# A change to a kernel

A Trainium2 kernel in Tile for eight cores. Each change is traced through the code before it is run; then its result is given, and at the end why.

## The inputs

From the reference program:

~~~python
kernel_name = 'mk_early_fusion_d1_tok_img768_r4_2d7279'
~~~

The reference program's inputs, by name, type and shape, before any split over the cores:

~~~text
x: bfloat16 [32, 3, 224, 224]
txt: bfloat16 [32, 77, 192]
L0_tok_W: bfloat16 [192, 768]
L0_tok_b: bfloat16 [192]
L0_ffn_fc1_w: bfloat16 [768, 192]
L0_ffn_fc1_b: bfloat16 [768]
L0_ffn_fc2_w: bfloat16 [192, 768]
L0_ffn_fc2_b: bfloat16 [192]
L0_ffn_gate_pair: bfloat16 [6, 2, 192]
L0_ffn_atom_in_w: bfloat16 [5, 768, 192]
L0_ffn_atom_in_b: bfloat16 [5, 768]
L0_ffn_atom_out_w: bfloat16 [5, 192, 768]
L0_ffn_atom_out_b: bfloat16 [5, 192]
L0_ffn_balance_bias: bfloat16 [6, 2]
~~~

## The kernel

This version passes the check below.

~~~python
from concourse import mybir, bass
from concourse.libnrt import PhysicalAddress, get_dma_mask_from_physical, logical_to_physical_core_id
BF = mybir.dt.bfloat16
F32 = mybir.dt.float32
ALU = mybir.AluOpType
AF = mybir.ActivationFunctionType
AX = mybir.AxisListType
EPS = 1e-5
NEG = -30000.0
SC = 1.0 / (192.0 ** 0.5)
ROWS = ("core_a", "core_b", "hbm")
def input_shard_spec():
    return {
        "x": (ROWS, None, None, None),
        "txt": (ROWS, None, None),
        "L0_ffn_atom_in_w": (None, ROWS, None),
        "L0_ffn_atom_in_b": (None, ROWS),
        "L0_ffn_atom_out_w": (None, None, ROWS),
    }
def kernel(tc, ins, outs):
    nc = tc.nc
    x, txt, out = ins["x"], ins["txt"], outs[0]
    tokW, tokb = ins["L0_tok_W"], ins["L0_tok_b"]
    fc1w, fc1b = ins["L0_ffn_fc1_w"], ins["L0_ffn_fc1_b"]
    fc2w, fc2b = ins["L0_ffn_fc2_w"], ins["L0_ffn_fc2_b"]
    gate, ainw, ainb = ins["L0_ffn_gate_pair"], ins["L0_ffn_atom_in_w"], ins["L0_ffn_atom_in_b"]
    aoutw, aoutb, balb = ins["L0_ffn_atom_out_w"], ins["L0_ffn_atom_out_b"], ins["L0_ffn_balance_bias"]
    land2 = nc.dram_tensor("land_t", [8, 68, 192], BF)
    GROUPS = [list(range(8))]
    with (
        tc.sbuf_pool(name="sb", bufs=1) as sb,
        tc.sbuf_pool(name="wk", bufs=3) as wk,
        tc.psum_pool(name="ps", bufs=8) as pp,
    ):
        def psum(shape, dtype=F32):
            return pp.tile(shape, dtype, name="pst", tag="ps")
        V, A, G, T = nc.vector, nc.scalar, nc.gpsimd, nc.tensor
        lands = [sb.tile([128, 8, 2, 192], BF, name=f"land{b}") for b in range(4)]
        PE, ACT, DVE, POOL, SP = mybir.EngineType.PE, mybir.EngineType.Activation, mybir.EngineType.DVE, mybir.EngineType.Pool, mybir.EngineType.SP
        ones = sb.tile([128, 128], BF, name="ones")
        V.memset(ones[:], 1.0)
        ident = sb.tile([128, 128], BF, name="ident")
        V.memset(ident[:], 0.0)
        wsb = sb.tile([96, 2, 2048], BF, name="wsb")
        xc = sb.tile([48, 4, 96], BF, name="xc")
        txtb = sb.tile([125, 2, 192], BF, name="txtb")
        xs = sb.tile([112, 2, 4096], BF, name="xs")
        h_t2 = sb.tile([128, 192], BF, name="h_t2")
        gt = sb.tile([24, 2, 192], BF, name="gt")
        bb = sb.tile([24, 2], BF, name="bb")
        ain_s = sb.tile([96, 992], BF, name="ain_s")
        aout_s = sb.tile([96, 992], BF, name="aout_s")
        ainT = sb.tile([97, 992], BF, name="ainT")
        aoutT = sb.tile([97, 5, 192], BF, name="aoutT")
        fc1s = sb.tile([128, 1184], BF, name="fc1s")
        fc2s = sb.tile([96, 2, 768], BF, name="fc2s")
        fc1T = sb.tile([97, 2, 768], BF, name="fc1T")
        fc2T = sb.tile([128, 6, 192], BF, name="fc2T")
        b2bc = sb.tile([128, 192], BF, name="b2bc")
        V.memset(xs[:, :, 3136:4096], 0.0)
        nc.sync.dma_start(out=wsb[:, :, 0:768], in_=tokW.rearrange("(k p) f -> p k f", p=96))
        for c in range(3):
            nc.scalar.dma_start(out=xc[16 * c:16 * c + 16], in_=x[:, c, 0:16, 0:96].rearrange("b p w -> p b w"))
        def load_x(b):
            q, h = b // 2, b % 2
            for c in range(3):
                nc.sync.dma_start(
                    out=xs[64 * h + 16 * c:64 * h + 16 * c + 16, q, 0:3136].rearrange("p (h w) -> p h w", w=224),
                    in_=x[b, c].rearrange("(h p) w -> p h w", p=16))
        G.affine_select(out=ident[:], in_=ident[:], pattern=[[-1, 128]], compare_op=ALU.not_equal, fill=1.0, base=0, channel_multiplier=1)
        load_x(0)
        load_x(1)
        for h in range(2):
            nc.gpsimd.dma_start(out=txtb[64 * h:64 * h + 60], in_=txt[h:4:2, 0:60, :].rearrange("b t d -> t b d"))
        for h in range(2):
            nc.gpsimd.dma_start(out=txtb[64 * h + 60:64 * h + 61], in_=tokb[None, None, :].to_broadcast([1, 2, 192]))
        load_x(2)
        load_x(3)
        nc.sync.dma_start(out=h_t2[:], in_=txt[:, 45:77, :])
        nc.sync.dma_start(out=gt[:], in_=gate[None].to_broadcast([4, 6, 2, 192]))
        nc.sync.dma_start(out=bb[:], in_=balb[None].to_broadcast([4, 6, 2]))
        nc.sync.dma_start(out=fc1s[:, 0:1152], in_=fc1w.rearrange("(p i) d -> p (i d)", i=6))
        nc.sync.dma_start(out=fc2s[:], in_=fc2w.rearrange("(k p) h -> p k h", p=96))
        nc.sync.dma_start(out=fc1T[96:97, 1, :].rearrange("o (i p) -> o i p", i=6), in_=fc1b[None].rearrange("o (p i) -> o i p", i=6))
        nc.sync.dma_start(out=b2bc[:], in_=fc2b[None].to_broadcast([128, 192]))
        nc.sync.dma_start(out=ain_s[:, 0:960].rearrange("p (a d) -> p a d", a=5), in_=ainw.rearrange("a h d -> h a d"))
        nc.sync.dma_start(out=aout_s[:, 0:960].rearrange("p (a d) -> p a d", a=10), in_=aoutw.rearrange("a (k p) h -> p (a k) h", p=96))
        G.memset(ainT[96:97, :], 0.0)
        nc.sync.dma_start(out=ainT[96:97, 0:960].rearrange("p (a k d) -> p a k d", a=5, k=2)[:, :, 1, :], in_=ainb[None])
        nc.sync.dma_start(out=aoutT[96:97], in_=aoutb[None])
        V.memset(wsb[:].rearrange("p k (a f) -> p k a f", a=2)[:, :, :, 768:1024].bitcast(F32), 0.0)
        for k in range(2):
            V.tensor_copy(wsb[:, k, 1024:1792], wsb[:, k, 0:768])
        e0 = sb.tile([128, 128], BF, name="e0")
        V.memset(e0[:], 0.0)
        for h in range(2):
            G.affine_select(out=e0[:], in_=e0[:], pattern=[[0, 128]], compare_op=ALU.not_equal, fill=1.0, base=-60 - 64 * h, channel_multiplier=1)
        zero = sb.tile([128, 128], BF, name="zero")
        V.memset(zero[:], 0.0)
        mR = sb.tile([128, 128], BF, name="mR")
        G.affine_select(out=mR[:], in_=zero[:], pattern=[[-1, 128]], compare_op=ALU.is_ge, fill=NEG, base=0, channel_multiplier=1)
        def sub_mask(name, P, blk, nb, lo=0):
            t = sb.tile([P, P], BF, name=name)
            G.affine_select(out=t[:].rearrange("p (b n) -> p b n", b=nb), in_=mR[0:P, 0:P].rearrange("p (b n) -> p b n", b=nb),
                            pattern=[[blk, nb], [0, blk]], compare_op=ALU.is_ge, fill=NEG, base=blk - 1, channel_multiplier=-1)
            if lo:
                G.memset(t[:].rearrange("p (b n) -> p b n", b=nb)[:, :, 0:lo], NEG)
            return t
        mRc = sub_mask("mRc", 24, 6, 4)
        e1 = sb.tile([128, 128], BF, name="e1")
        V.memset(e1[:], 0.0)
        for h in range(2):
            G.affine_select(out=e1[:, 68:128], in_=e1[:, 68:128], pattern=[[1, 60]], compare_op=ALU.not_equal, fill=1.0, base=64 * h, channel_multiplier=-1)
            G.affine_select(out=e1[:, 0:68], in_=e1[:, 0:68], pattern=[[0, 68]], compare_op=ALU.not_equal, fill=1.0, base=-60 - 64 * h, channel_multiplier=1)
        mR2 = sub_mask("mR2", 128, 32, 4, 15)
        gsend = sb.tile([128, 4, 24], BF, name="gsend")
        V.memset(gsend[:], 0.0)
        hid = sb.tile([97, 384], BF, name="hid")
        yv = [sb.tile([128, 2, 224], BF, name=f"yv{b}") for b in range(4)]
        yvt = sb.tile([128, 224], BF, name="yvt")
        yvc = sb.tile([24, 194], BF, name="yvc")
        for b in range(4):
            V.memset(yv[b][:, :, 192:224], 0.0)
        V.memset(yvt[:, 192:224], 0.0)
        y2s = [sb.tile([128, 2, 224], BF, name=f"y2s{b}") for b in range(4)]
        y2st = sb.tile([128, 224], BF, name="y2st")
        for t in y2s:
            V.memset(t[:, :, 192:224], 0.0)
        V.memset(y2st[:, 192:224], 0.0)
        V.memset(ain_s[:, 960:992], 0.0)
        V.memset(aout_s[:, 960:992], 0.0)
        V.memset(fc1s[:, 1152:1184], 0.0)
        V.memset(ainT[0:96, 960:992], 0.0)
        y2T = [sb.tile([97, 2, 256], BF, name=f"y2T{b}") for b in range(4)]
        y2Tt = sb.tile([97, 2, 68], BF, name="y2Tt")
        sel = sb.tile([128, 68], BF, name="sel")
        G.tensor_copy(sel[:].rearrange("p (b n) -> p b n", b=4), ident[:].rearrange("p (b n) -> p b n", b=4)[:, :, 15:32])
        pl = sb.tile([128, 8, 2, 192], BF, name="pl")
        parts = sb.tile([128, 2, 192], BF, name="parts")
        ev = sb.tile([128, 4, 8, 24], BF, name="ev")
        WT = sb.tile([128, 16, 192], BF, name="WT")
        warm_in = sb.tile([128, 2], F32, name="warm_in")
        V.memset(warm_in[:], 0.0)
        nh = sb.tile([128, 2], F32, name="nh")
        V.memset(nh[:], -0.5)
        ph = sb.tile([128, 2], F32, name="ph")
        V.memset(ph[:], 0.5)
        def ln_rstd(srcs, P, n):
            st = wk.tile([128, n, 6], F32, name=f"st{n}")
            mv = wk.tile([128, n, 2], F32, name=f"mv{n}")
            rs = wk.tile([128, n, 1], F32, name=f"rs{n}")
            for j in range(n):
                V.bn_stats(st[:P, j], srcs[j])
            for j in range(n):
                V.bn_aggr(mv[:P, j], st[:P, j])
            V.tensor_scalar(rs[:P], mv[:P, :, 1:2], EPS, None, ALU.add)
            G.tensor_tensor(rs[:P], rs[:P], nh[:P, 0:n, None], ALU.pow)
            return mv, rs
        def normalize(dst, src, mv, rs, j, P):
            V.tensor_scalar(dst, src, mv[:P, j, 0:1], rs[:P, j], ALU.subtract, ALU.mult)
        def rowmax_neg(src, dst):
            V.tensor_reduce(dst, src, AX.X, ALU.max, negate=True)
        def warm():
            w = psum([128, 512])
            for _ in range(8):
                T.matmul(w[:].rearrange("p (a b) -> p a b", a=4), lhsT=ones[:], rhs=ones[:, None, :].to_broadcast([128, 4, 128]), start=True, stop=True)
            for t in (parts[:].rearrange("p a b -> p (a b)").rearrange("p (a b) -> p a b", b=128), pl[:].rearrange("p r a b -> p (r a b)").rearrange("p (a b) -> p a b", b=128)):
                A.copy(t, zero[:, None, :].to_broadcast([128, t.shape[1], 128]))
            A.activation(warm_in[:, 1:2], warm_in[:, 0:1], AF.Exp)
        def w_tok():
            for g in range(4):
                pw_ps = psum([128, 4, 192], BF)
                for u in range(4):
                    pw = 4 * g + u
                    for k in range(2):
                        T.transpose(pw_ps[:, u, 96 * k:96 * k + 96], wsb[:, k, pw:pw + 2033:16], ident[0:96, 0:96])
                (V.tensor_copy if g % 2 == 0 else A.copy)(WT[:, 4 * g:4 * g + 4, :], pw_ps[:])
        def w_fc1(k):
            p1 = psum([128, 6, 128], BF)
            for i in range(6):
                o = 192 * i + 96 * k
                T.transpose(p1[:, i, :], fc1s[:, o:o + 128], ident[:])
            A.copy(fc1T[0:96, k, :], p1[0:96].rearrange("p i c -> p (i c)"))
        def w_fc2(i0):
            p2 = psum([128, 3, 192], BF)
            for i in range(3):
                for k in range(2):
                    T.transpose(p2[:, i, 96 * k:96 * k + 96], fc2s[:, k, i0 + i:768:6], ident[0:96, 0:96])
            A.copy(fc2T[:, i0:i0 + 3, :], p2[:])
        def w_ain():
            p = psum([128, 10, 96], BF)
            for a in range(10):
                T.transpose(p[:, a, :], ain_s[:, 96 * a:96 * a + 128], ident[0:96, 0:96])
            A.copy(ainT[0:96, 0:960].rearrange("p (a d) -> p a d", a=10), p[0:96])
        def w_aout():
            p = psum([128, 10, 96], BF)
            for a in range(10):
                T.transpose(p[:, a, :], aout_s[:, 96 * a:96 * a + 128], ident[0:96, 0:96])
            A.copy(aoutT[0:96].rearrange("p a (k d) -> p (a k) d", k=2), p[0:96])
        C = {}
        def cls_tok():
            hp = psum([24, 192])
            for pw in range(16):
                T.matmul(hp[:], lhsT=xc[:, :, pw:96:16], rhs=WT[0:48, pw, :], start=(pw == 0), stop=False)
            T.matmul(hp[:], lhsT=e0[0:61, 0:24], rhs=txtb[0:61, 0, :], start=False, stop=True)
            hs_ = sb.tile([24, 192], F32, name="hc")
            V.tensor_copy(hs_[:], hp[:])
            C["ln"] = ln_rstd([hs_[:]], 24, 1)
            C["hs"] = hs_
        def cls_n():
            mv, rs = C["ln"]
            normalize(yvc[:, 0:192], C["hs"][:], mv, rs, 0, 24)
        def cls_gates():
            sq = sb.tile([24, 4], F32, name="sqc")
            junk = sb.tile([24, 192], F32, name="junkc")
            bd = sb.tile([24, 1], F32, name="bdc")
            V.scalar_tensor_tensor(junk[:], gt[:, 0, :], 1.0, gt[:, 0, :], ALU.mult, ALU.mult, accum_out=sq[:, 0:1])
            V.scalar_tensor_tensor(junk[:], gt[:, 1, :], 1.0, gt[:, 1, :], ALU.mult, ALU.mult, accum_out=sq[:, 1:2])
            G.tensor_tensor(sq[:, 0:2], sq[:, 0:2], ph[0:24, 0:2], ALU.pow)
            V.tensor_scalar(sq[:, 0:2], sq[:, 0:2], 1e-12, None, ALU.max)
            V.reciprocal(sq[:, 0:2], sq[:, 0:2])
            V.tensor_tensor(bd[:], bb[:, 0:1], bb[:, 1:2], ALU.subtract)
            C["sq"], C["junk"], C["bd"] = sq, junk, bd
            G.memset(hid[96:97], 0.125)
            for t in y2T + [y2Tt]:
                G.memset(t[96:97, 1, :], 1.0)
        def hot(n):
            w = psum([128, 512])
            for _ in range(n):
                T.matmul(w[:].rearrange("p (a b) -> p a b", a=4), lhsT=ones[:], rhs=ones[:, None, :].to_broadcast([128, 4, 128]), start=True, stop=True)
        def cls_T():
            pt = psum([96, 2, 24], BF)
            for k in range(2):
                T.transpose(pt[:, k, :], yvc[:, 96 * k:96 * k + 96], ident[0:24, 0:24])
            C["yT"] = sb.tile([96, 2, 24], BF, name="yTc")
            V.tensor_copy(C["yT"][:], pt[:])
        def cls_S():
            s = psum([24, 24])
            for k in range(2):
                T.matmul(s[:], lhsT=C["yT"][:, k, :], rhs=C["yT"][:, k, :], start=(k == 0), stop=False)
            T.matmul(s[:], lhsT=ident[0:24, 0:24], rhs=mRc[:], start=False, stop=True)
            nm = sb.tile([24, 1], F32, name="nmc")
            rowmax_neg(s[:], nm[:])
            V.tensor_scalar(nm[:], nm[:], SC, None, ALU.mult)
            C["s"], C["nm"] = s, nm
        def cls_E():
            C["P"] = sb.tile([24, 24], BF, name="Pc")
            C["rs"] = sb.tile([24, 1], F32, name="rsc")
            A.activation(C["P"][:], C["s"][:], AF.Exp, bias=C["nm"][:], scale=SC, accum_out=C["rs"][:])
        def cls_PT():
            pt = psum([24, 24], BF)
            T.transpose(pt[:], C["P"][:], ident[0:24, 0:24])
            C["PT"] = sb.tile([24, 24], BF, name="PTc")
            V.tensor_copy(C["PT"][:], pt[:])
            V.reciprocal(C["rs"][:], C["rs"][:])
        def cls_P():
            pv = psum([24, 192])
            T.matmul(pv[:], lhsT=C["PT"][:], rhs=yvc[:, 0:192], start=True, stop=True)
            h2 = sb.tile([24, 192], F32, name="h2c")
            V.scalar_tensor_tensor(h2[:], pv[:], C["rs"][:], C["hs"][:], ALU.mult, ALU.add)
            C["h2"] = h2
            C["ln"] = ln_rstd([h2[:]], 24, 1)
            C["h2b"] = sb.tile([24, 192], BF, name="h2cb")
            G.tensor_copy(C["h2b"][:], h2[:])
        def cls_n2():
            mv, rs = C["ln"]
            yf = sb.tile([24, 192], F32, name="yfc")
            normalize(yf[:], C["h2"][:], mv, rs, 0, 24)
            yx = sb.tile([24, 2, 98], BF, name="yxc")
            G.memset(yx[:, 1, 96:97], 1.0)
            G.memset(yx[:, 1, 97:98], 0.0)
            G.tensor_copy(yx[:, :, 0:96], yf[:].rearrange("p (k f) -> p k f", k=2))
            sq, junk = C["sq"], C["junk"]
            V.scalar_tensor_tensor(junk[:], yf[:], 1.0, yf[:], ALU.mult, ALU.mult, accum_out=sq[:, 2:3])
            G.tensor_tensor(sq[:, 2:3], sq[:, 2:3], ph[0:24, 0:1], ALU.pow)
            C["yx"], C["yf"] = yx, yf
        def cls_dots():
            dt = sb.tile([24, 2], F32, name="dtc")
            for r in range(2):
                V.scalar_tensor_tensor(C["junk"][:], C["yf"][:], 1.0, gt[:, r, :], ALU.mult, ALU.mult, accum_out=dt[:, r:r + 1])
            C["dt"] = dt
        def cls_g1():
            sq, dt = C["sq"], C["dt"]
            V.tensor_scalar(sq[:, 2:3], sq[:, 2:3], 1e-12, None, ALU.max)
            V.reciprocal(sq[:, 3:4], sq[:, 2:3])
            V.scalar_tensor_tensor(dt[:], dt[:], sq[:, 3:4], sq[:, 0:2], ALU.mult, ALU.mult)
            d = sb.tile([24, 4], F32, name="ddc")
            V.scalar_tensor_tensor(d[:, 0:1], dt[:, 0:1], C["bd"][:], dt[:, 1:2], ALU.add, ALU.subtract)
            V.scalar_tensor_tensor(d[:, 1:2], d[:, 0:1], -1.0, d[:, 0:1], ALU.mult, ALU.max)
            A.activation(d[:, 2:3], d[:, 1:2], AF.Tanh, scale=0.5)
            C["d"] = d
        def cls_g2():
            d = C["d"]
            V.tensor_scalar(d[:, 3:4], d[:, 2:3], 0.5, 0.5, ALU.mult, ALU.add)
            V.scalar_tensor_tensor(C["yx"][:, 0, 96:97], d[:, 0:1], 0.0, d[:, 3:4], ALU.is_ge, ALU.mult)
            V.scalar_tensor_tensor(C["yx"][:, 0, 97:98], d[:, 0:1], 0.0, d[:, 3:4], ALU.is_lt, ALU.mult)
        def cls_G():
            pt2 = psum([98, 4, 24], BF)
            for k in range(2):
                T.transpose(pt2[0:96, 2 + k, :], C["h2b"][:, 96 * k:96 * k + 96], ident[0:24, 0:24])
            for k in range(2):
                T.transpose(pt2[0:98, k, :], C["yx"][:, k, :], ident[0:24, 0:24])
            V.tensor_copy(gsend[0:98, 0:2, :], pt2[0:98, 0:2, :])
            V.tensor_copy(gsend[0:96, 2:4, :], pt2[0:96, 2:4, :])
        yT = [sb.tile([96, 2, 2, 256], BF, name=f"yTq{q}") for q in range(2)]
        yTt = sb.tile([96, 2, 128], BF, name="yTt")
        hs = [sb.tile([128, 2, 192], F32, name=f"hs{b}") for b in range(4)]
        h2 = [sb.tile([128, 2, 192], F32, name=f"h2_{b}") for b in range(4)]
        h2b = [sb.tile([128, 2, 192], BF, name=f"h2b_{b}") for b in range(4)]
        h2t = sb.tile([128, 192], F32, name="h2t")
        h2bt = sb.tile([128, 192], BF, name="h2bt")
        S = {}
        def tok(q, j):
            t0, m = ((0, 128), (128, 68))[j]
            hp = [psum([128, 192]) for _ in range(2)]
            for h in range(2):
                T.matmul(hp[h][:], lhsT=(e0, e1)[j][64 * h:64 * h + 61, :], rhs=txtb[64 * h:64 * h + 61, q, :], start=True, stop=False, tile_position=(64 * h, 0))
            for pw in range(16):
                for h in range(2):
                    s0 = t0 * 16 + pw
                    mm = 128
                    T.matmul(hp[h][0:mm, :],
                             lhsT=xs[64 * h:64 * h + 48, q, s0:(t0 + mm) * 16:16],
                             rhs=WT[64 * h:64 * h + 48, pw, :],
                             start=False, stop=(pw == 15), tile_position=(64 * h, 0))
            for h in range(2):
                A.copy(hs[2 * q + h][:, j, :], hp[h][:])
            S["ln", q, j] = ln_rstd([hp[0][:], hp[1][:]], 128, 2)
        def tok_n(q, j):
            mv, rs = S["ln", q, j]
            for h in range(2):
                normalize(yv[2 * q + h][:, j, 0:192], hs[2 * q + h][:, j, :], mv, rs, h, 128)
        def attn_T(q, j):
            pt = psum([128, 2, 2, 128], BF)
            for h in range(2):
                for k in range(2):
                    T.transpose(pt[:, k, h, :], yv[2 * q + h][:, j, 96 * k:96 * k + 128], ident[:])
            A.copy(yT[q][:, :, :, 128 * j:128 * j + 128], pt[0:96])
        def attn_S(b):
            y = yT[b // 2][:, :, b % 2, :]
            s = psum([128, 384])
            T.matmul(s[:, 0:128], lhsT=ident[:], rhs=mR[:], start=True, stop=False)
            for k in range(2):
                T.matmul(s[:, 0:128], lhsT=y[:, k, 0:128], rhs=y[:, k, 0:128], start=False, stop=(k == 1))
            T.matmul(s[:, 128:384], lhsT=y[:, 0, 128:256], rhs=y[:, 0, :], start=True, stop=False)
            T.matmul(s[:, 256:384], lhsT=ident[:], rhs=mR[:], start=False, stop=False)
            T.matmul(s[:, 128:384], lhsT=y[:, 1, 128:256], rhs=y[:, 1, :], start=False, stop=True)
            nm = wk.tile([128, 2], F32, name="nm")
            rowmax_neg(s[:, 0:128], nm[:, 0:1])
            rowmax_neg(s[:, 128:384], nm[:, 1:2])
            V.tensor_scalar(nm[:], nm[:], SC, None, ALU.mult)
            S[b] = (s, nm)
        def attn_E(b):
            s, nm = S[b]
            P = wk.tile([128, 384], BF, name="P")
            rs = wk.tile([128, 2], F32, name="rsum")
            A.activation(P[:, 0:128], s[:, 0:128], AF.Exp, bias=nm[:, 0:1], scale=SC, accum_out=rs[:, 0:1])
            A.activation(P[:, 128:384], s[:, 128:384], AF.Exp, bias=nm[:, 1:2], scale=SC, accum_out=rs[:, 1:2])
            S[b] = (P, rs)
        def attn_PT(b):
            P, rs = S[b]
            pt = psum([128, 3, 128], BF)
            for i in range(3):
                T.transpose(pt[:, i, :], P[:, 128 * i:128 * i + 128], ident[:])
            PT = wk.tile([128, 3, 128], BF, name="PT")
            A.copy(PT[:], pt[:])
            S[b] = (PT, rs)
        def attn_P(b):
            PT, rs = S[b]
            pv = psum([128, 2, 192])
            T.matmul(pv[:, 0, :], lhsT=PT[:, 0, :], rhs=yv[b][:, 0, 0:192], start=True, stop=True)
            for i in range(2):
                T.matmul(pv[:, 1, :], lhsT=PT[:, 1 + i, :], rhs=yv[b][:, i, 0:192], start=(i == 0), stop=(i == 1))
            V.reciprocal(rs[:], rs[:])
            for j in range(2):
                V.scalar_tensor_tensor(h2[b][:, j, :], pv[:, j, :], rs[:, j:j + 1], hs[b][:, j, :], ALU.mult, ALU.add)
            S["ln", b] = ln_rstd([h2[b][:, 0, :], h2[b][:, 1, :]], 128, 2)
        def attn_n(b):
            mv, rs = S["ln", b]
            for j in range(2):
                normalize(y2s[b][:, j, 0:192], h2[b][:, j, :], mv, rs, j, 128)
            G.tensor_tensor(h2b[b][:], h2[b][:], b2bc[:, None, :].to_broadcast([128, 2, 192]), ALU.add)
        def attn_Y(b):
            y2 = y2s[b]
            pt = psum([128, 2, 256], BF)
            for j in range(2):
                for k in range(2):
                    T.transpose(pt[:, k, 128 * j:128 * j + 128], y2[:, j, 96 * k:96 * k + 128], ident[:])
            A.copy(y2T[b][0:96], pt[0:96])
        def t2_pre():
            S["ln", "t"] = ln_rstd([h_t2[:]], 128, 1)
        def t2_n():
            mv, rs = S["ln", "t"]
            normalize(yvt[:, 0:192], h_t2[:], mv, rs, 0, 128)
        def t2_T():
            pt = psum([128, 2, 128], BF)
            for k in range(2):
                T.transpose(pt[:, k, :], yvt[:, 96 * k:96 * k + 128], ident[:])
            V.tensor_copy(yTt[:], pt[0:96])
        def t2_S():
            s = psum([128, 384])
            for k in range(2):
                T.matmul(s[:, 256:384], lhsT=yTt[:, k, :], rhs=yTt[:, k, :], start=(k == 0), stop=False)
            T.matmul(s[:, 256:384], lhsT=ident[:], rhs=mR2[:], start=False, stop=True)
            for k in range(2):
                for b in range(4):
                    T.matmul(s[32 * b:32 * b + 32, 0:256], lhsT=yTt[:, k, 32 * b:32 * b + 32], rhs=yT[b // 2][:, k, b % 2, :],
                             start=(k == 0), stop=(k == 1), tile_position=(0, 32 * b))
            nm = wk.tile([128, 2], F32, name="nm")
            rowmax_neg(s[:], nm[:, 0:1])
            V.tensor_scalar(nm[:, 0:1], nm[:, 0:1], SC, None, ALU.mult)
            S["t"] = (s, nm)
        def t2_E():
            s, nm = S["t"]
            P = wk.tile([128, 384], BF, name="P")
            rs = wk.tile([128, 2], F32, name="rsum")
            A.activation(P[:], s[:], AF.Exp, bias=nm[:, 0:1], scale=SC, accum_out=rs[:, 0:1])
            S["t"] = (P, rs)
        def t2_PT():
            P, rs = S["t"]
            pt = psum([128, 3, 128], BF)
            for i in range(3):
                T.transpose(pt[:, i, :], P[:, 128 * i:128 * i + 128], ident[:])
            PT = wk.tile([128, 3, 128], BF, name="PT")
            A.copy(PT[:], pt[:])
            S["t"] = (PT, rs)
        def t2_P():
            PT, rs = S["t"]
            pv = psum([128, 192])
            T.matmul(pv[:], lhsT=PT[:, 2, :], rhs=yvt[:, 0:192], start=True, stop=False)
            for tt in range(2):
                for b in range(4):
                    T.matmul(pv[32 * b:32 * b + 32, :], lhsT=PT[:, tt, 32 * b:32 * b + 32], rhs=yv[b][:, tt, 0:192],
                             start=False, stop=(tt == 1), tile_position=(0, 32 * b))
            V.reciprocal(rs[:, 0:1], rs[:, 0:1])
            V.scalar_tensor_tensor(h2t[:], pv[:], rs[:, 0:1], h_t2[:], ALU.mult, ALU.add)
            S["ln", "t"] = ln_rstd([h2t[:]], 128, 1)
        def t2_n2():
            mv, rs = S["ln", "t"]
            normalize(y2st[:, 0:192], h2t[:], mv, rs, 0, 128)
            G.tensor_tensor(h2bt[:], h2t[:], b2bc[:], ALU.add)
        def t2_Y():
            y2 = y2st
            pt = psum([128, 2, 128], BF)
            for k in range(2):
                T.transpose(pt[:, k, :], y2[:, 96 * k:96 * k + 128], ident[:])
            for k in range(2):
                A.copy(y2Tt[0:96, k, :].rearrange("p (b n) -> p b n", b=4), pt[0:96, k, :].rearrange("p (b n) -> p b n", b=4)[:, :, 15:32])
        ob = [sb.tile([128, 2, 192], BF, name=f"ob{b}") for b in range(4)]
        ob2 = sb.tile([68, 192], BF, name="obt")
        def ffn1(b):
            N, yy = (256, y2T[b]) if b != "t" else (68, y2Tt)
            g = wk.tile([128, 6, N], BF, name="gt" if b == "t" else "gm")
            per = min(6, 512 // N)
            for i0 in range(0, 6, per):
                f = psum([128, per, N])
                for i in range(per):
                    for k in range(2):
                        K = 96 + k
                        T.matmul(f[:, i, :], lhsT=fc1T[0:K, k, 128 * (i0 + i):128 * (i0 + i) + 128], rhs=yy[0:K, k, :], start=(k == 0), stop=(k == 1))
                A.activation(g[:, i0:i0 + per, :], f[:], AF.Gelu)
            S["g", b] = g
        def ffn2(b):
            g = S["g", b]
            if b == "t":
                o = psum([68, 192])
                T.matmul(o[:], lhsT=sel[:], rhs=h2bt[:], start=True, stop=False)
                for i in range(6):
                    T.matmul(o[:], lhsT=g[:, i, :], rhs=fc2T[:, i, :], start=False, stop=(i == 5))
                V.tensor_copy(ob2[:], o[:])
                return
            o = psum([128, 2, 192])
            for j in range(2):
                for tt in range(2):
                    T.matmul(o[64 * tt:64 * tt + 64, j, :], lhsT=ident[:, j:j + 127:2], rhs=h2b[b][:, tt, :], start=True, stop=False, tile_position=(0, 64 * tt))
                for i in range(6):
                    T.matmul(o[:, j, :], lhsT=g[:, i, j:j + 255:2], rhs=fc2T[:, i, :], start=False, stop=(i == 5))
            (A.copy if b % 2 else V.tensor_copy)(ob[b][:], o[:])
        def experts():
            tw = psum([128, 2, 2])
            evt = ev[:].rearrange("p k r (b n) -> p k (r b) n", n=6)
            for n in range(6):
                p0 = 32 * (n % 4)
                T.matmul(tw[p0:p0 + 32, n // 4, :], lhsT=evt[:, 0, :, n], rhs=ident[:, 96:98], start=True, stop=True, tile_position=(0, p0))
            ws = sb.tile([128, 2, 2], F32, name="ws")
            V.tensor_copy(ws[:, 0, :], tw[:, 0, :])
            V.tensor_copy(ws[0:64, 1, :], tw[0:64, 1, :])
            hp = psum([128, 384])
            sets = [(0, slice(0, 2), 0), (1, slice(2, 4), 64), (2, slice(4, 6), 128), (3, slice(0, 5, 2), 192), (4, slice(1, 6, 2), 288)]
            for a, sl, o in sets:
                n = 64 if a < 3 else 96
                for k in range(2):
                    K = 96 + k
                    T.matmul(hp[:, o:o + n], lhsT=ainT[0:K, 192 * a + 96 * k:192 * a + 96 * k + 128], rhs=evt[0:K, k, :, sl].rearrange("p i n -> p n i"), start=(k == 0), stop=(k == 1))
            A.activation(hid[0:96], hp[0:96], AF.Gelu)
            C["ws"] = ws
        def experts2():
            ws = C["ws"]
            pA = psum([128, 2, 192])
            pB = psum([64, 2, 192])
            for n in range(6):
                left = n // 2
                right = 3 + n % 2
                lcol = left * 64 + (n % 2) * 32
                rcol = 192 + (n % 2) * 96 + (n // 2) * 32
                tgt = pA if n < 4 else pB
                p0 = 32 * (n % 4)
                for r, (col, dst) in enumerate(((lcol, right), (rcol, left))):
                    T.matmul(tgt[p0:p0 + 32, r, :], lhsT=hid[0:97, col:col + 32], rhs=aoutT[0:97, dst, :], start=True, stop=True, tile_position=(0, p0))
            for t, (pt, P) in enumerate(((pA, 128), (pB, 64))):
                tmp = sb.tile([128, 192], F32, name=f"ext{t}")
                V.tensor_scalar(tmp[0:P], pt[0:P, 0, :], ws[0:P, t, 0:1], None, ALU.mult)
                V.scalar_tensor_tensor(parts[0:P, t, :], pt[0:P, 1, :], ws[0:P, t, 1:2], tmp[0:P], ALU.mult, ALU.add)
        def fin():
            f = psum([128, 2, 192])
            evt = ev[:].rearrange("p k r (b n) -> p k (r b) n", n=6)
            ff = f[:].rearrange("p a b -> p (a b)")
            T.matmul(ff, lhsT=ident[:], rhs=parts[:].rearrange("p a b -> p (a b)"), start=True, stop=False)
            for n in range(6):
                p0 = 32 * (n % 4)
                for k in range(2):
                    T.matmul(f[p0:p0 + 32, n // 4, 96 * k:96 * k + 96], lhsT=evt[0:96, 2 + k, :, n], rhs=ident[0:96, 0:96], start=False, stop=False, tile_position=(0, p0))
            for r in range(1, 8):
                T.matmul(ff, lhsT=ident[:], rhs=pl[:, r].rearrange("p a b -> p (a b)"), start=False, stop=(r == 7))
            fo = sb.tile([128, 2, 192], BF, name="fo")
            V.tensor_copy(fo[:, 0, :], f[:, 0, :])
            V.tensor_copy(fo[0:64, 1, :], f[0:64, 1, :])
            nc.sync.dma_start(out=out[:, 0:4, :].rearrange("i n d -> n i d"), in_=fo[:, 0, :])
            nc.sync.dma_start(out=out[:, 4:6, :].rearrange("i n d -> n i d"), in_=fo[0:64, 1, :])
        with tc.collective(replica_groups=GROUPS, shared_outs=[ev[:], pl[:]] + [l[:] for l in lands] + [land2[:]], sems=7) as cc:
            def to_rank0(sem, pairs, acq, stores, own=()):
                for arm in tc.SwitchCoreId([POOL, SP], n=128):
                    me = arm.logical % 8
                    base = arm.logical - me
                    def ph_(r):
                        return logical_to_physical_core_id(base + r, arm.node_id_4, trn_type="TRN2")
                    tgt = ph_(0)
                    if me:
                        pa = PhysicalAddress.from_phys(tgt, node_id=arm.node_id_4)
                        mask = get_dma_mask_from_physical(arm.pa.phys, tgt)
                        for dst, src in pairs(me):
                            cc.remote_dma(dst, src, remote_sem=sem, pid=pa.pnc, routing_id=pa.rid, dma_engine_mask=mask)
                    else:
                        for o, i in own:
                            nc.sync.dma_start(out=o, in_=i)
                        cc.wait_entry_barrier(synchronizes=acq)
                        tot = sum(bin(get_dma_mask_from_physical(ph_(r), tgt)).count("1") for r in range(1, 8))
                        cc.wait_inc(sem, tot * len(pairs(1)), acquire=acq)
                        for o, i in stores:
                            nc.sync.dma_start(out=o, in_=i)
            def bcast():
                inc = cc.remote_dma_broadcast_einops(ev[:], gsend[:], remote_sem=cc.sems[0], repeat="R p k f -> S p k R f")
                cc.wait_inc(cc.sems[0], inc, acquire=[ev[:]])
            def send_parts():
                to_rank0(cc.sems[1], lambda me: [(pl[:, me], parts[:])], [pl[:]], [])
            def send(b):
                if b == "t":
                    to_rank0(cc.sems[6], lambda me: [(land2[me], ob2[:])], [land2[:]],
                             [(out[4:32, 256:273, :].rearrange("b t d -> b (t d)"),
                               land2[1:8].rearrange("r (b t) d -> (r b) (t d)", b=4))],
                             [(out[0:4, 256:273, :], ob2[:])])
                    return
                to_rank0(cc.sems[2 + b],
                         lambda me: [(lands[b][:, me].rearrange("p a d -> p (a d)"), ob[b][:].rearrange("p a d -> p (a d)"))],
                         [lands[b][:]],
                         [(out[4 + b:32:4, 6:256, :].rearrange("r (p a) d -> p r (a d)", a=2), lands[b][3:128, 1:8].rearrange("p r a d -> p r (a d)"))],
                         [(out[b, 6:256, :].rearrange("(p a) d -> p (a d)", a=2), ob[b][3:128].rearrange("p a d -> p (a d)"))])
            with tc.manual_schedule(engines={PE, ACT, DVE}):
                warm()
                w_tok()
                hot(2)
                cls_tok()
                hot(2)
                cls_n()
                tok(0, 0)
                cls_T()
                t2_pre()
                tok(0, 1)
                tok_n(0, 0)
                cls_S()
                cls_E()
                tok(1, 0)
                t2_n()
                attn_T(0, 0)
                tok_n(0, 1)
                cls_PT()
                cls_gates()
                tok(1, 1)
                attn_T(0, 1)
                tok_n(1, 0)
                cls_P()
                attn_S(0)
                attn_T(1, 0)
                attn_E(0)
                tok_n(1, 1)
                attn_S(1)
                attn_T(1, 1)
                t2_T()
                attn_PT(0)
                attn_E(1)
                w_fc1(0)
                attn_S(2)
                attn_P(0)
                attn_PT(1)
                attn_S(3)
                attn_E(2)
                attn_P(1)
                w_fc1(1)
                attn_PT(2)
                attn_E(3)
                attn_n(0)
                t2_S()
                attn_P(2)
                attn_PT(3)
                attn_Y(0)
                attn_n(1)
                t2_E()
                w_fc2(0)
                attn_P(3)
                attn_Y(1)
                cls_n2()
                attn_n(2)
                t2_PT()
                w_fc2(3)
                ffn1(0)
                cls_dots()
                attn_Y(2)
                t2_P()
                attn_n(3)
                cls_g1()
                ffn1(1)
                t2_n2()
                ffn2(0)
                send(0)
                cls_g2()
                attn_Y(3)
                cls_G()
                bcast()
                ffn1(2)
                ffn2(1)
                send(1)
                t2_Y()
                w_ain()
                ffn1(3)
                w_aout()
                ffn2(2)
                send(2)
                experts()
                ffn1("t")
                experts2()
                send_parts()
                ffn2(3)
                send(3)
                ffn2("t")
                send("t")
                fin()
~~~

## The check

Each version is built for the chip and then run in the instruction-level simulator with its race detector on. The run must end, and the outputs must be finite and agree with the reference within bounds. A version can fail by a data race, a semaphore race, a deadlock, NaN or inf, wrong values, a read of memory that it has not written, or a refusal by the build. The simulator fills memory that was never written with NaN and refuses most reads of bytes that still belong to an earlier tile. Tile gives a tile its slot at its first write; tiles of one tag take their slots in the order in which the code first writes them, while other ready work may be reordered; a deadlock over slots is found when the kernel is built.

## Change 1, to the kernel above

~~~diff
--- before.py
+++ after.py
@@ -61,21 +61,23 @@
         nc.sync.dma_start(out=wsb[:, :, 0:768], in_=tokW.rearrange("(k p) f -> p k f", p=96))
         for c in range(3):
             nc.scalar.dma_start(out=xc[16 * c:16 * c + 16], in_=x[:, c, 0:16, 0:96].rearrange("b p w -> p b w"))
-        def load_x(b):
+        def load_x(b, h0, h1, eng=nc.sync):
             q, h = b // 2, b % 2
             for c in range(3):
-                nc.sync.dma_start(
-                    out=xs[64 * h + 16 * c:64 * h + 16 * c + 16, q, 0:3136].rearrange("p (h w) -> p h w", w=224),
-                    in_=x[b, c].rearrange("(h p) w -> p h w", p=16))
+                eng.dma_start(
+                    out=xs[64 * h + 16 * c:64 * h + 16 * c + 16, q, 224 * h0:224 * h1].rearrange("p (h w) -> p h w", w=224),
+                    in_=x[b, c].rearrange("(h p) w -> p h w", p=16)[:, h0:h1, :])
         G.affine_select(out=ident[:], in_=ident[:], pattern=[[-1, 128]], compare_op=ALU.not_equal, fill=1.0, base=0, channel_multiplier=1)
-        load_x(0)
-        load_x(1)
+        load_x(0, 0, 10)
+        load_x(1, 0, 10, nc.scalar)
+        load_x(0, 10, 14)
+        load_x(1, 10, 14)
         for h in range(2):
             nc.gpsimd.dma_start(out=txtb[64 * h:64 * h + 60], in_=txt[h:4:2, 0:60, :].rearrange("b t d -> t b d"))
         for h in range(2):
             nc.gpsimd.dma_start(out=txtb[64 * h + 60:64 * h + 61], in_=tokb[None, None, :].to_broadcast([1, 2, 192]))
-        load_x(2)
-        load_x(3)
+        load_x(2, 0, 14)
+        load_x(3, 0, 14)
         nc.sync.dma_start(out=h_t2[:], in_=txt[:, 45:77, :])
         nc.sync.dma_start(out=gt[:], in_=gate[None].to_broadcast([4, 6, 2, 192]))
         nc.sync.dma_start(out=bb[:], in_=balb[None].to_broadcast([4, 6, 2]))
@@ -164,8 +166,7 @@
             w = psum([128, 512])
             for _ in range(8):
                 T.matmul(w[:].rearrange("p (a b) -> p a b", a=4), lhsT=ones[:], rhs=ones[:, None, :].to_broadcast([128, 4, 128]), start=True, stop=True)
-            for t in (parts[:].rearrange("p a b -> p (a b)").rearrange("p (a b) -> p a b", b=128), pl[:].rearrange("p r a b -> p (r a b)").rearrange("p (a b) -> p a b", b=128)):
-                A.copy(t, zero[:, None, :].to_broadcast([128, t.shape[1], 128]))
+            A.copy(parts[:].rearrange("p a b -> p (a b)").rearrange("p (a b) -> p a b", b=128), zero[:, None, :].to_broadcast([128, 3, 128]))
             A.activation(warm_in[:, 1:2], warm_in[:, 0:1], AF.Exp)
         def w_tok():
             for g in range(4):
@@ -569,10 +570,9 @@
                 warm()
                 w_tok()
                 hot(2)
+                tok(0, 0)
                 cls_tok()
-                hot(2)
                 cls_n()
-                tok(0, 0)
                 cls_T()
                 t2_pre()
                 tok(0, 1)
~~~

### Trace

1. The hunks in order.
 - Hunk 1: `load_x` gains `h0, h1, eng`. It now writes `xs[..., q, 224*h0:224*h1]` from `[:, h0:h1, :]`. Images 0 and 1 are each loaded in two pieces (0 to 10, 10 to 14), with image 1's first piece on `nc.scalar`. Images 2 and 3 load whole.
 - Hunk 2: `warm()` keeps the zero copy into `parts` with the literal count 3 and drops the zero copy into `pl`.
 - Hunk 3: `tok(0, 0)` moves in front of `cls_tok()`, and the second `hot(2)` goes. This touches the PSUM tag `ps` (8 slots) and the `wk` tags `st1/mv1/rs1` and `st2/mv2/rs2`.

2. Shapes of the split load. For `load_x(0, 0, 10)`, q=0 and h=0. At c=0 the destination is partitions 0 to 15, columns 0 to 2239, viewed as [16, 10, 224]. The source `x[0, 0]` rearranged is [16, 14, 224], cut to [16, 10, 224], so the two match. `load_x(0, 10, 14)` writes columns 2240 to 3135 as [16, 4, 224]. The union is 0 to 3135, and the memset of `xs[:, :, 3136:4096]` covers the rest. For image 1, c=2, the partitions are 64+32=96 to 111, inside the 112 rows. Images 2 and 3 with 0 to 14 give columns 0 to 3135, exactly as before.

3. Does `tok(0, 0)` read anything late or unwritten? With j=0 and t0=0, `lhsT=xs[64*h:64*h+48, q, s0:2048:16]` with pw=0 to 15 reads columns up to 2047, all inside the first piece (2240). With j=1 it reads 2048 to 4095, which needs the first piece, the second piece and the memset. Tile tracks all three writers as ordinary writes to `xs` and puts in the waits. The Trainium skill (DMA page) says that issuing from SP or ACT leads to the same 16 engines and that neither queue gives completion order, so only semaphores count. Those come from the tile accesses, and the two pieces touch disjoint bytes. A plain bf16 copy from ACT is legal HWDGE, with no cast or accumulate.

4. Literal 3 in the `parts` copy. `parts` is [128, 2, 192], or 384 elements per partition, and 384/128 = 3. The view is [128, 3, 128] and the broadcast source is [128, 3, 128], so it is the same instruction as before. It still zeroes `parts[64:128, 1, :]`, which `experts2` never fills (P=64 for t=1). `fin` and the remote send read those bytes, and this line supplies them.

5. The moved `tok(0, 0)` and the slots of `ps`. First writes in order: `warm` 1, `w_tok` 2 to 5, `hot` 6, `tok(0, 0)` 7 and 8, then `cls_tok` takes the 9th allocation. That reuses the slot of `warm`'s `w`, whose matmuls are done and which nobody reads. `cls_T` is the 10th and takes a `w_tok` slot after its copy. The copies out of `w_tok` precede these on ACT and DVE in program order. `tok(0, 1)` takes the 11th and 12th. No engine's listed order places a reader behind something that needs that reader, so no cycle appears.

6. The `wk` tags with bufs=3. For n=1 the order is `cls_tok`, then `t2_pre`, with `cls_n` between them. For n=2 it is `tok(0,0)`, `tok(0,1)`, then `tok_n(0,0)`, then `tok(1,0)`, as before. `normalize` in `cls_n` reads `C["ln"]` and `C["hs"]`, both set by the preceding `cls_tok`. `yvc` is written before `cls_T` reads it. The fourth n=2 set is `tok(1,1)`, and set 1 was last read by `tok_n(0,0)` earlier on DVE. These close.

7. Is the removed `hot(2)` waited on by anything? It wrote only a PSUM tile that nobody reads. It takes no semaphore of the kernel's own and leaves only clock warmth behind.

8. Who now writes `pl`? The remaining accesses are these.
 - `send_parts`: `lambda me: [(pl[:, me], parts[:])]`, with the acquire on `pl[:]`.
 - `fin`: `for r in range(1, 8): T.matmul(ff, lhsT=ident[:], rhs=pl[:, r]...)`.
 In `to_rank0`, `tgt = ph_(0)`, so every remote write lands in rank 0's `pl`. On rank 0, r=1 is written by rank 1, r=4 by rank 4 and r=7 by rank 7, each with all 128 partitions and both halves. `cc.wait_inc(cc.sems[1], tot * len(pairs(1)), acquire=[pl[:]])` waits for them. Slot 0 is not read. Rank 0 is therefore complete without the zero copy.

9. What do ranks 1 to 7 hold? On rank 3, me=3 takes the `if me:` arm: it sends `parts` to rank 0, with no `wait_inc` and no local write of `pl`. No other rank targets rank 3's `pl`. Yet `fin()` is outside any arm of `SwitchCoreId`, so rank 3 runs all seven matmuls over `pl[:, 1]` to `pl[:, 7]`. Formerly `A.copy(t, zero...)` put 24*128 = 3072 zeros there, which is 8*2*192, the whole tile. With that gone, no instruction writes those bytes on rank 3.

10. Could the read be harmless? `lands` and `land2` are also unwritten on ranks 1 to 7, but their only reads are in `stores`, inside the rank-0 arm. `ev` is filled on every rank by the broadcast. `pl` is the only shared buffer read on every rank and filled on one. The simulator's fill makes `rhs` NaN. The accumulating matmul adds it in `ff`, then `V.tensor_copy(fo[:, 0, :], f[:, 0, :])` moves NaN to `fo`, and the two output DMAs carry it to `out[:, 0:4]` and `out[:, 4:6]` on those ranks. Rank 0's own output stays finite. Rank 0 alone writes the full `out`, so a comparison of final values may look only there. The check also concerns NaN on the way, and the first `pl` matmul on a nonzero rank meets it on every schedule.

11. Does dropping the copy also open a race on rank 0? The zero copy was a local write that had to precede the remote ones. Without it there is one writer fewer, and the wait with its acquire still orders the arrivals before `fin`. No new race arises, and PSUM use in `fin` is unchanged.

12. Weighing. The split loads cover every column, and the reordering closes on slots and tags. The remaining fault is the lost initialisation of `pl` on ranks 1 to 7, read unconditionally in `fin`. It is certain on every schedule and shows as NaN through the PE into `fo` and `out`. It could be reported instead as a never-written read, or escape if only rank 0's results are examined. The forecast is failure by NaN in `fin` on the nonzero ranks.

Verdict before the run: it produces NaN or inf (chance of passing: 20 in 100).

### Result

The version read memory that it had not written, or went out of bounds.

~~~text
concourse.bass_interp.WorkerFailure: Worker process crashed during simulation: 2 (exit code 1), 3 (exit code 1), 4 (exit code 1), 5 (exit code 1), 6 (exit code 1), 7 (exit code 1), 8 (exit code 1)
Worker 2 raised RuntimeError: Attempt to read data for sbuf tensor pl_244 (id: 53) accessed memory that's uninitialized
(The other workers' errors are in this exception's `raised`, and on stderr.)
~~~

## Trying a fix

Step 9 of the trace found it: workers 2 to 8 are ranks 1 to 7, and `pl_244` is the `pl` whose zero copy left `warm()`. A repair must zero `pl` on every rank before arrivals; a Pool memset outside the collective does so without returning the copy to ACT.

~~~diff
--- before.py
+++ after.py
@@ -139,4 +139,5 @@
         G.tensor_copy(sel[:].rearrange("p (b n) -> p b n", b=4), ident[:].rearrange("p (b n) -> p b n", b=4)[:, :, 15:32])
         pl = sb.tile([128, 8, 2, 192], BF, name="pl")
+        G.memset(pl[:], 0.0)
         parts = sb.tile([128, 2, 192], BF, name="parts")
         ev = sb.tile([128, 4, 8, 24], BF, name="ev")
~~~

The memset covers all 3072 columns of `pl` on every rank, so `fin` adds zeros on ranks 1 to 7, and rank 0 reads seven arrivals. The new risk is a race between this write and remote writes into rank 0's `pl`; the memset precedes the collective and its entry signals, so that risk looks small. No space, PSUM slot or count changes. A fault in the moved `tok(0, 0)` could still show, but steps 5 and 6 hold. Chance of passing: 89 in 100.

The patched version passed the check.

The run confirms that a Pool `G.memset(pl[:], 0.0)` cures the refused read, with the ACT copy into `pl` still absent from `warm()`; it was not run on a chip. It gives up the saved write of `pl`, which is now Pool work. "must zero `pl` on every rank" is too wide: rank 0 receives slots 1 to 7, and slot 0 is not read. Placing the `pl` matmuls of `fin()` under a rank-0 arm would also remove the read on ranks 1 to 7; that was not run.

## Why change 1 failed

The rule is the check's, confirmed by the message for a plain matmul's operand: such a read of unwritten bytes is refused, whether or not the result is used later. The zero copy of `pl` in `warm()` protected the unconditional matmuls of `fin()` before the change.

On a chip (not run) the stray bytes would reach only a nonzero rank's `fo` and first six rows of `out`. Even in the passing kernel those ranks sum zeros in place of their peers' parts and never store the rows from 6 on. Rank 0 reads slots 1 to 7, all delivered. The repair therefore satisfies the check and changes no result that rank 0 gives.

The trace in hindsight. The cause was reached, but the way of failing was not: NaN was forecast, and the result is a refused read. Steps 8 and 9 decided it, by listing who writes `pl` on rank 0 and on rank 3.

Step 10 is false in "The simulator's fill makes `rhs` NaN" and the path through `fo` to `out` built on it: the read of `pl` raised an error first. Step 12 repeats this in "failure by NaN in `fin`". Both steps hedged, with an escape if only rank 0 were compared and "could be reported instead as a never-written read". The result bears out the second hedge.

The patched version keeps the split loads and the moved `tok(0, 0)`, and it passed. That agrees with steps 2, 3, 5 and 6, which found those parts sound.

To carry over. When a change deletes the zero fill of a buffer that remote writes fill on one rank only, list the reads that each other rank executes, outside the rank arms or inside its own, and ask who writes those bytes there. In this simulator such a read by a plain matmul, as in `fin()`, is refused at the reading instruction, before any NaN can travel.
